# A change to a kernel

A Trainium2 kernel in Tile. Each change is traced through the code before it is run; then its result is given, and at the end why.

## The inputs

From the reference program:

~~~python
kernel_name = 'mk_seq_postln_d1_jaxref_r4_c802eb'
_drawn_inputs = setup_inputs
def setup_inputs(seed: int=0):
    np.random.seed(seed)
    _w = jnp.asarray
    def _L0_attn_setup():
        import jax, jax.numpy as jnp
        import numpy as np
        import math
        D_MODEL = 512
        NUM_HEADS = 16
        HEAD_DIM = D_MODEL // NUM_HEADS
        key = jax.random.key(seed)
        k_x, k_wqkv, k_bqkv, k_wo, k_bo = jax.random.split(key, 5)
        B, S = (2, 512)
        scale = 1.0 / math.sqrt(D_MODEL)
        return {'x': jax.random.normal(k_x, (B, S, D_MODEL), dtype=jnp.float32), 'w_qkv': jax.random.normal(k_wqkv, (3 * D_MODEL, D_MODEL), dtype=jnp.float32) * scale, 'b_qkv': jax.random.normal(k_bqkv, (3 * D_MODEL,), dtype=jnp.float32) * 0.01, 'w_out': jax.random.normal(k_wo, (D_MODEL, D_MODEL), dtype=jnp.float32) * scale, 'b_out': jax.random.normal(k_bo, (D_MODEL,), dtype=jnp.float32) * 0.01}
    _L0_attn_in = _L0_attn_setup()
    def _L0_ffn_setup():
        import jax, jax.numpy as jnp
        import numpy as np
        @jax.custom_vjp
        def ste_sign(x):
            return jnp.sign(x)
        def _ste_fwd(x):
            return (jnp.sign(x), None)
        def _ste_bwd(_, g):
            return (g,)
        ste_sign.defvjp(_ste_fwd, _ste_bwd)
        D_MODEL = 512
        D_HIDDEN = 2048
        key = jax.random.key(seed)
        k_x, k_up, k_dn = jax.random.split(key, 3)
        x = jax.random.normal(k_x, (2, 512, D_MODEL), dtype=jnp.float32)
        up_weight = jax.random.normal(k_up, (D_HIDDEN, D_MODEL), dtype=jnp.float32) * 0.02
        down_weight = jax.random.normal(k_dn, (D_MODEL, D_HIDDEN), dtype=jnp.float32) * 0.02
        up_scale = jnp.ones((D_HIDDEN,), dtype=jnp.float32)
        down_scale = jnp.ones((D_MODEL,), dtype=jnp.float32)
        output_scale = jnp.ones((1,), dtype=jnp.float32)
        return {'x': x, 'up_weight': up_weight, 'down_weight': down_weight, 'up_scale': up_scale, 'down_scale': down_scale, 'output_scale': output_scale}
    _L0_ffn_in = _L0_ffn_setup()
    _d = {'L0_attn_x': _L0_attn_in['x'], 'L0_attn_w_qkv': _L0_attn_in['w_qkv'], 'L0_attn_b_qkv': _L0_attn_in['b_qkv'], 'L0_attn_w_out': _L0_attn_in['w_out'], 'L0_attn_b_out': _L0_attn_in['b_out'], 'L0_ffn_up_weight': _L0_ffn_in['up_weight'], 'L0_ffn_down_weight': _L0_ffn_in['down_weight'], 'L0_ffn_up_scale': _L0_ffn_in['up_scale'], 'L0_ffn_down_scale': _L0_ffn_in['down_scale'], 'L0_ffn_output_scale': _L0_ffn_in['output_scale']}
    _x0 = _d['L0_attn_x']
    _d['L0_attn_x'] = jax.random.normal(jax.random.fold_in(jax.random.key(seed), 1), (2, 1024, 512), dtype=_x0.dtype)
    del _x0
    return _d
def setup_inputs(seed=0):
    import zlib
    import numpy as np
    out = dict(_drawn_inputs(seed))
    spreads = {'L0_ffn_up_scale': (1.0, 0.2), 'L0_ffn_down_scale': (1.0, 0.2)}
    factors = {'L0_attn_b_qkv': 6.112, 'L0_attn_b_out': 6.961}
    for name, (base, spread) in spreads.items():
        noise = np.random.default_rng([zlib.crc32(name.encode()), seed]).standard_normal(out[name].shape)
        drawn = base * np.exp(spread * noise) if base else spread * noise
        out[name] = jnp.asarray(drawn.astype(out[name].dtype))
    for name, factor in factors.items():
        out[name] = (out[name] * factor).astype(out[name].dtype)
    return out
~~~

## The kernel

This version passes the check below.

~~~python
import math
from contextlib import ExitStack
import concourse.bass as bass
import concourse.tile as tile
from concourse import mybir
from concourse.bass import ts
from concourse.masks import make_identity
from concourse._compat import with_exitstack
F32 = mybir.dt.float32
F32R = mybir.dt.float32r
AF = mybir.ActivationFunctionType
ALU = mybir.AluOpType
AX = mybir.AxisListType
PSUM = bass.MemoryType.PSUM
P = 128
EPS = 1e-5
MASKED = -3.0e38
@with_exitstack
def kernel_body(
    ctx: ExitStack,
    tc: tile.TileContext,
    x: bass.AP,
    xT: bass.AP,
    w_qkvT: bass.AP,
    b_qkvP: bass.AP,
    b_v: bass.AP,
    w_outT: bass.AP,
    b_out: bass.AP,
    up_wT: bass.AP,
    down_wT: bass.AP,
    up_scaleP: bass.AP,
    down_scale: bass.AP,
    output_scale: bass.AP,
    out: bass.AP,
    B: int,
    H: int,
):
    nc = tc.nc
    NT, D = x.shape
    F = up_wT.shape[1]
    S = NT // B
    HD = D // H
    NC = D // P
    HPC = P // HD
    NQ = S // P
    NFC = F // P
    TB = 512
    TPB = TB // P
    scale = 1.0 / math.sqrt(HD)
    NU = HPC
    const = ctx.enter_context(tc.tile_pool(name="const", bufs=1))
    ident = const.tile([P, P], F32, tag="ident", name="ident")
    make_identity(nc, ident)
    mask = const.tile([P, P], F32, tag="mask", name="mask")
    nc.gpsimd.memset(mask, 0.0)
    nc.gpsimd.affine_select(
        out=mask,
        in_=mask,
        compare_op=ALU.is_ge,
        fill=MASKED,
        base=0,
        pattern=[[-1, P]],
        channel_multiplier=1,
    )
    epst = const.tile([P, 1], F32, tag="eps", name="epst")
    nc.gpsimd.memset(epst, EPS)
    bqk = const.tile([P, b_qkvP.shape[1]], F32, tag="bqk", name="bqk")
    nc.gpsimd.dma_start(bqk, b_qkvP)
    ups = const.tile([P, NFC], F32, tag="ups", name="ups")
    nc.gpsimd.dma_start(ups, up_scaleP)
    osc = const.tile([P, 1], F32, tag="osc", name="osc")
    nc.gpsimd.dma_start(osc, output_scale.to_broadcast([P, 1]))
    bo = const.tile([P, D], F32, tag="bo", name="bo")
    nc.gpsimd.dma_start(bo, b_out.to_broadcast([P, D]))
    x1 = [const.tile([P, NQ, D], F32, tag=f"x1_{b}", name=f"x1_{b}") for b in range(B)]
    with ExitStack() as c1:
        right = c1.enter_context(ExitStack())
        wp = right.enter_context(tc.tile_pool(name="wqkv", bufs=2, side="right"))
        xp = right.enter_context(tc.tile_pool(name="xT", bufs=1, side="right"))
        hl = right.enter_context(tc.tile_pool(name="halves", bufs=1, side="right"))
        kq = c1.enter_context(tc.tile_pool(name="stacks", bufs=2))
        vp = c1.enter_context(tc.tile_pool(name="v", bufs=2))
        wop = c1.enter_context(tc.tile_pool(name="wout", bufs=1))
        pbuf = c1.enter_context(tc.tile_pool(name="probs", bufs=4))
        ptb = c1.enter_context(tc.tile_pool(name="probsT", bufs=4))
        sm = c1.enter_context(tc.tile_pool(name="small", bufs=6))
        rows = c1.enter_context(tc.tile_pool(name="rows", bufs=1))
        ap = c1.enter_context(tc.tile_pool(name="atT", bufs=1))
        p_sc = c1.enter_context(tc.tile_pool(name="p_sc", bufs=2, space=PSUM))
        p_t = c1.enter_context(tc.tile_pool(name="p_t", bufs=2, space=PSUM))
        p_o = c1.enter_context(tc.tile_pool(name="p_o", bufs=1, space=PSUM))
        p_f = c1.enter_context(tc.tile_pool(name="p_f", bufs=1, space=PSUM))
        load = {"DVE": 0.0, "ACT": 0.0}
        def evict(out, in_, n):
            cost = {"DVE": 60 + n / 0.96, "ACT": 170 + n / 1.2}
            e = min(load, key=lambda k: load[k] + cost[k])
            load[e] += cost[e]
            if e == "DVE":
                nc.vector.tensor_copy(out, in_)
            else:
                nc.scalar.copy(out, in_)
        xts, weights, made = {}, {}, {}
        def load_x(b):
            t = xp.tile([P, NC, S], F32, tag="xT", name=f"xT_{b}")
            for c in range(NC):
                for t0 in range(0, S, TB):
                    nc.sync.dma_start(
                        t[:, c, t0 : t0 + TB], xT[ts(c, P), b * S + t0 : b * S + t0 + TB]
                    )
            xts[b] = t
        def load_w(b, e):
            w = wp.tile([P, NC, 3, P], F32, tag="w", name=f"w_{b}_{e}")
            for n in (1, 0, 2):
                nc.scalar.dma_start(
                    w[:, :, n, :],
                    w_qkvT[:, n * D + e * P : n * D + (e + 1) * P].rearrange(
                        "(c p) f -> p c f", p=P
                    ),
                )
            weights[b, e] = w
        def project(b, e):
            if e == 0:
                load_x(b)
            load_w(b, e)
            xt, w = xts[b], weights.pop((b, e))
            stacks = []
            for n in (1, 0):
                hi = hl.tile([P, S], F32R, tag="hi", name=f"hi_{b}_{e}_{n}")
                lo = hl.tile([P, S], F32R, tag="lo", name=f"lo_{b}_{e}_{n}")
                for t0 in range(0, S, TB):
                    ps = p_f.tile([P, TB], F32, tag="f", name=f"ps_{b}_{e}_{n}_{t0}")
                    for c in range(NC):
                        nc.tensor.matmul(
                            ps,
                            lhsT=w[:, c, n, :],
                            rhs=xt[:, c, t0 : t0 + TB],
                            start=(c == 0),
                            stop=(c == NC - 1),
                        )
                        if c < NC - 1:
                            yield 4
                    full = hl.tile([P, TB], F32, tag="full", name=f"full_{b}_{e}_{n}_{t0}", bufs=2)
                    bias = bqk[:, n * NC + e : n * NC + e + 1]
                    if n == 0:
                        nc.vector.tensor_scalar(full, ps, bias, scale, ALU.add, ALU.mult)
                    else:
                        nc.scalar.activation(full, ps, AF.Identity, bias=bias)
                    h = hi[:, t0 : t0 + TB]
                    nc.gpsimd.tensor_copy(h, full)
                    nc.gpsimd.tensor_tensor(
                        lo[:, t0 : t0 + TB], full, h.bitcast(F32), ALU.subtract
                    )
                    yield 4
                st = kq.tile([P, NU, S], F32R, tag=f"st{n}", name=f"st_{b}_{e}_{n}")
                for g in range(4):
                    half = (hi, lo)[g % 2 if n else g // 2]
                    for u in range(NU):
                        nc.sync.dma_start(
                            st[ts(g, HD), u, :].bitcast(F32), half[ts(u, HD), :].bitcast(F32)
                        )
                stacks.append(st)
            v = vp.tile([P, NQ, P], F32, tag="v", name=f"v_{b}_{e}")
            for t0 in range(0, NQ, 4):
                ps = p_f.tile([P, 4, P], F32, tag="f", name=f"ps_{b}_{e}_v_{t0}")
                for t in range(4):
                    for c in range(NC):
                        nc.tensor.matmul(
                            ps[:, t, :],
                            lhsT=xt[:, c, ts(t0 + t, P)],
                            rhs=w[:, c, 2, :],
                            start=(c == 0),
                            stop=(c == NC - 1),
                        )
                        if (t, c) != (3, NC - 1):
                            yield 1
                evict(v[:, t0 : t0 + 4, :], ps, 4 * P)
                yield 1
            made[b, e] = (stacks[1], stacks[0], v)
        PROJECT = 2 * 2 * NC * 4 + NQ * NC
        wout = wop.tile([P, NC, D], F32, tag="wout", name="wout")
        class Unit:
            def __init__(self, b, e, i, heads):
                self.e, self.i, self.heads = e, i, heads
                self.n = f"{b}_{e}_{i}_{heads[0]}"
                self.N, self.W = (i + 1) * P, 2 * TB // len(heads)
                self.q4, self.k4, self.v = made[b, e]
            def scores(self):
                i, N, W, n, G = self.i, self.N, self.W, self.n, len(self.heads)
                sc = p_sc.tile([P, 2 * TB], F32, tag="sc", name=f"sc_{n}")
                for j, u in enumerate(self.heads):
                    for k0 in range(0, N, TB):
                        k1 = min(k0 + TB, N)
                        nc.tensor.matmul(
                            sc[:, j * W + k0 : j * W + k1],
                            lhsT=self.q4[:, u, ts(i, P)],
                            rhs=self.k4[:, u, k0:k1],
                            start=True,
                            stop=True,
                        )
                        if (j, k1) != (G - 1, N):
                            yield
                sc3 = sc.rearrange("p (g w) -> p g w", g=G)
                nc.vector.tensor_tensor(
                    sc3[:, :, ts(i, P)],
                    sc3[:, :, ts(i, P)],
                    mask[:, None, :].to_broadcast([P, G, P]),
                    ALU.add,
                )
                nm = sm.tile([P, G], F32, tag="nm", name=f"nm_{n}")
                nc.vector.tensor_reduce(nm, sc3[:, :, :N], AX.X, ALU.max, negate=True)
                pr = pbuf.tile([P, 2 * TB], F32, tag="pr", name=f"pr_{n}")
                sums = sm.tile([P, G], F32, tag="sums", name=f"sums_{n}")
                for j in range(G):
                    nc.scalar.activation(
                        pr[:, j * W : j * W + N],
                        sc[:, j * W : j * W + N],
                        AF.Exp,
                        bias=nm[:, j : j + 1],
                        accum_out=sums[:, j : j + 1],
                    )
                nc.vector.reciprocal(sums, sums)
                for j in range(G):
                    nc.gpsimd.tensor_scalar(
                        pr[:, j * W : j * W + N],
                        pr[:, j * W : j * W + N],
                        sums[:, j : j + 1],
                        1.0,
                        ALU.mult,
                        ALU.mult,
                    )
                self.pr = pr
                load["DVE"] += 400 + G * (P + N) / 0.96
                load["ACT"] += G * (390 + N / 1.2)
                yield
            def transposes(self):
                n, W = self.n, self.W
                blocks = [
                    j * W + k * P for j in range(len(self.heads)) for k in range(self.i + 1)
                ]
                pt = self.pt = ptb.tile([P, 8, P], F32, tag="pt", name=f"pt_{n}")
                for g in range(0, len(blocks), 4):
                    some = blocks[g : g + 4]
                    tp = p_t.tile([P, 4, P], F32, tag="tp", name=f"tp_{n}_{g}")
                    for k, at in enumerate(some):
                        nc.tensor.transpose(tp[:, k, :], self.pr[:, at : at + P], ident)
                        if k < len(some) - 1:
                            yield
                    m = len(some)
                    evict(pt[:, g : g + m, :], tp[:, :m, :], m * P)
                    yield
        class Step:
            def __init__(self, b, e, i, groups):
                self.b, self.e, self.i = b, e, i
                self.units = [Unit(b, e, i, g) for g in groups]
                self.cost = 128 * sum(len(g) for g in groups) * (i + 1)
            def values(self):
                b, e, i = self.b, self.e, self.i
                if self.units[0].heads[0] == 0:
                    po[b, e, i] = p_o.tile([P, P], F32, tag="po", name=f"po_{b}_{e}_{i}")
                to, v = po[b, e, i], self.units[0].v
                each = [
                    (u, x.pt, j * (i + 1))
                    for x in self.units
                    for j, u in enumerate(x.heads)
                ]
                for k in range(i + 1):
                    for u, pt, at in each:
                        nc.tensor.matmul(
                            to[ts(u, HD), :],
                            lhsT=v[:, k, ts(u, HD)],
                            rhs=pt[:, at + k, :],
                            start=(k == 0),
                            stop=(k == i),
                        )
                if self.units[-1].heads[-1] == NU - 1:
                    nc.vector.tensor_scalar(
                        atT[b][:, e, ts(i, P)],
                        po.pop((b, e, i)),
                        bqk[:, 2 * NC + e : 2 * NC + e + 1],
                        None,
                        ALU.add,
                    )
                    if e == NC - 1:
                        out_of_heads.append(output(b, i))
        po, atT, out_of_heads, mv = {}, {}, [], {}
        def output(b, i):
            xb = rows.tile([P, D], F32, tag="xb", name=f"xb_{b}_{i}")
            nc.sync.dma_start(xb, x[ts(b * NQ + i, P), :])
            nc.gpsimd.tensor_tensor(xb, xb, bo, ALU.add)
            yield 4
            py = p_f.tile([P, D], F32, tag="f", name=f"py_{b}_{i}")
            for c in range(NC):
                nc.tensor.matmul(
                    py,
                    lhsT=atT[b][:, c, ts(i, P)],
                    rhs=wout[:, c, :],
                    start=(c == 0),
                    stop=(c == NC - 1),
                )
                if c < NC - 1:
                    yield 4
            y = x1[b][:, i, :]
            nc.vector.tensor_tensor(y, py, xb, ALU.add)
            st = sm.tile([P, 6], F32, tag="st", name=f"st_{b}_{i}")
            nc.vector.bn_stats(st, y)
            nc.vector.bn_aggr(mv[b][:, i, :], st)
            if i == NQ - 1:
                m, yb = mv[b], x1[b]
                rs = sm.tile([P, NQ], F32, tag="rs", name=f"rs_{b}")
                nc.scalar.activation(rs, m[:, :, 1], AF.Sqrt, bias=epst)
                nc.vector.reciprocal(rs, rs)
                for t in range(NQ):
                    nc.vector.tensor_scalar(
                        yb[:, t, :],
                        yb[:, t, :],
                        m[:, t, 0:1],
                        rs[:, t : t + 1],
                        ALU.subtract,
                        ALU.mult,
                    )
            yield 4
        chunks = [(b, e) for b in range(B) for e in range(NC)]
        HALVES = {0: [[[0, 1, 2, 3]]], 1: [[[0, 1, 2, 3]]]}
        HALVES |= {i: [[[0, 1]], [[2, 3]]] for i in (2, 3)}
        HALVES |= {i: [[[0], [1]], [[2], [3]]] for i in range(4, NQ)}
        ALL = 128 * NU * NQ * (NQ + 1) / 2
        filler, owed = iter(()), 0.0
        def fill(budget):
            nonlocal owed
            owed += budget
            while owed > 0:
                if out_of_heads:
                    got = next(out_of_heads[0], None)
                    if got is None:
                        out_of_heads.pop(0)
                        continue
                else:
                    got = next(filler, None)
                    if got is None:
                        owed = 0.0
                        return
                owed -= got
        def between(first, second, budget):
            a, z = list(first), list(second)
            n = max(len(a), len(z), 1)
            done = [0, 0]
            for k in range(n):
                for s, gens in enumerate((a, z)):
                    want = (k + 1) * len(gens) // n
                    while done[s] < want:
                        gens[done[s]]()
                        done[s] += 1
                fill(budget / n)
        def products(gen, n):
            return [lambda: next(gen)] * n
        def run(step, before, budget):
            n = max(len(step.units) if step else 0, len(before.units) if before else 0)
            for k in range(n):
                a, z = [], []
                if step and k < len(step.units):
                    u = step.units[k]
                    a = products(u.scores(), len(u.heads) * (1 if u.N <= TB else 2))
                if before and k < len(before.units):
                    u = before.units[k]
                    z = products(u.transposes(), len(u.heads) * (u.i + 1))
                between(a, z, budget / n)
        for got in project(0, 0):
            pass
        nc.sync.dma_start(wout, w_outT.rearrange("(c p) e -> p c e", p=P))
        late = []
        for at, (b, e) in enumerate(chunks):
            if e == 0:
                atT[b] = ap.tile([P, NC, S], F32, tag="atT", name=f"atT_{b}")
                mv[b] = sm.tile([P, NQ, 2], F32, tag=f"mv{b}", name=f"mv_{b}", bufs=1)
            if at + 1 < len(chunks):
                filler = project(*chunks[at + 1])
            if at == 0:
                fill(0.3 * PROJECT)
            steps = [Step(b, e, i, g) for i in range(NQ) for g in HALVES[i]]
            for s in steps:
                run(s, late[-1] if late else None, PROJECT * s.cost / ALL)
                if len(late) == 2:
                    late.pop(0).values()
                late.append(s)
            fill(2 * PROJECT)
            owed = 0.0
        run(None, late[-1], 0)
        for s in late:
            s.values()
        for gen in out_of_heads:
            for got in gen:
                pass
        out_of_heads.clear()
    upp = ctx.enter_context(tc.tile_pool(name="up", bufs=1))
    up = [upp.tile([P, NC, TB], F32R, tag=f"up{g}", name=f"up{g}") for g in range(F // TB)]
    raw = ctx.enter_context(tc.tile_pool(name="raw", bufs=2))
    def load_signs(dst, src):
        w = raw.tile([P, NC, TB], F32, tag="raw", name="raw")
        nc.sync.dma_start(w, src.rearrange("(c p) f -> p c f", p=P))
        nc.scalar.activation(dst, w, AF.Sign)
    for g in range(F // TB):
        load_signs(up[g], up_wT[:, ts(g, TB)])
    dnp = ctx.enter_context(tc.tile_pool(name="down", bufs=1))
    xtp = ctx.enter_context(tc.tile_pool(name="x1T", bufs=2))
    hp = ctx.enter_context(tc.tile_pool(name="hid", bufs=4))
    op = ctx.enter_context(tc.tile_pool(name="outs", bufs=3))
    sm2 = ctx.enter_context(tc.tile_pool(name="small2", bufs=4))
    p_x = ctx.enter_context(tc.tile_pool(name="p_x", bufs=2, space=PSUM))
    p_u = ctx.enter_context(tc.tile_pool(name="p_u", bufs=2, space=PSUM))
    p_d = ctx.enter_context(tc.tile_pool(name="p_d", bufs=1, space=PSUM))
    dsc = dnp.tile([P, D], F32, tag="dsc", name="dsc")
    nc.gpsimd.dma_start(dsc, down_scale.to_broadcast([P, D]))
    NG = NFC // 4
    down = [dnp.tile([P, 4, D], F32R, tag=f"dn{g}", name=f"dn{g}") for g in range(NG)]
    def turn(tb):
        b, t0 = divmod(tb * TPB, NQ)
        hi = xtp.tile([P, NC, TB], F32R, tag="x1H", name=f"x1H_{tb}")
        lo = xtp.tile([P, NC, TB], F32R, tag="x1L", name=f"x1L_{tb}")
        for t in range(TPB):
            tp = p_x.tile([P, NC, P], F32, tag="tp", name=f"tpx_{tb}_{t}")
            for c in range(NC):
                nc.tensor.transpose(tp[:, c, :], x1[b][:, t0 + t, ts(c, P)], ident)
            nc.scalar.copy(hi[:, :, ts(t, P)], tp)
            nc.vector.tensor_tensor(
                lo[:, :, ts(t, P)], tp, hi[:, :, ts(t, P)].bitcast(F32), ALU.subtract
            )
        return hi, lo
    parts = turn(0)
    for g in range(NG):
        load_signs(down[g], down_wT[g * 4 * P : (g + 1) * 4 * P, :])
    BEHIND = 2
    for tb in range(NT // TB):
        b, t0 = divmod(tb * TPB, NQ)
        hi, lo = parts
        pds = [p_d.tile([P, D], F32, tag=f"pd{t}", name=f"pd_{tb}_{t}") for t in range(TPB)]
        hids = {}
        def second(f):
            hh, hl = hids.pop(f)
            for t in range(TPB):
                for n, h in enumerate((hh, hl)):
                    nc.tensor.matmul(
                        pds[t],
                        lhsT=h[:, ts(t, P)],
                        rhs=down[f // 4][:, f % 4, :],
                        start=(f == 0 and n == 0),
                        stop=(f == NFC - 1 and n == 1),
                    )
        for f in range(NFC):
            pu = p_u.tile([P, TB], F32, tag="pu", name=f"pu_{tb}_{f}")
            for c in range(NC):
                for n, xp in enumerate((hi, lo)):
                    nc.tensor.matmul(
                        pu,
                        lhsT=up[f // TPB][:, c, ts(f % TPB, P)],
                        rhs=xp[:, c, :],
                        start=(c == 0 and n == 0),
                        stop=(c == NC - 1 and n == 1),
                    )
            hf = hp.tile([P, TB], F32, tag="hf", name=f"hf_{tb}_{f}")
            nc.scalar.activation(hf, pu, AF.Relu, scale=ups[:, f : f + 1])
            hh = hp.tile([P, TB], F32R, tag="hh", name=f"hh_{tb}_{f}")
            nc.vector.tensor_copy(hh, hf)
            hl = hp.tile([P, TB], F32R, tag="hl", name=f"hl_{tb}_{f}")
            nc.vector.tensor_tensor(hl, hf, hh.bitcast(F32), ALU.subtract)
            hids[f] = hh, hl
            if f >= BEHIND:
                second(f - BEHIND)
        if tb + 1 < NT // TB:
            parts = turn(tb + 1)
        for f in range(NFC - BEHIND, NFC):
            second(f)
        for t in range(TPB):
            y = op.tile([P, D], F32, tag="y", name=f"y_{tb}_{t}")
            nc.vector.scalar_tensor_tensor(y, pds[t], osc, dsc, ALU.mult, ALU.mult)
            nc.gpsimd.tensor_tensor(y, y, x1[b][:, t0 + t, :], ALU.add)
            st = sm2.tile([P, 6], F32, tag="st", name=f"st2_{tb}_{t}")
            nc.vector.bn_stats(st, y)
            m = sm2.tile([P, 2], F32, tag="m", name=f"m2_{tb}_{t}")
            nc.vector.bn_aggr(m, st)
            rs = sm2.tile([P, 1], F32, tag="rs", name=f"rs2_{tb}_{t}")
            nc.scalar.activation(rs, m[:, 1:2], AF.Sqrt, bias=epst)
            nc.vector.reciprocal(rs, rs)
            nc.vector.tensor_scalar(y, y, m[:, 0:1], rs, ALU.subtract, ALU.mult)
            nc.sync.dma_start(out[ts(tb * TPB + t, P), :], y)
def kernel(
    L0_attn_x,
    L0_attn_w_qkv,
    L0_attn_b_qkv,
    L0_attn_w_out,
    L0_attn_b_out,
    L0_ffn_up_weight,
    L0_ffn_down_weight,
    L0_ffn_up_scale,
    L0_ffn_down_scale,
    L0_ffn_output_scale,
):
    import numpy as np
    import concourse.bacc as bacc
    from concourse.bass_utils import run_bass_kernel_spmd
    heads = 16
    x = np.asarray(L0_attn_x)
    B, S, D = x.shape
    x = x.reshape(B * S, D)
    b_qkv, up_scale = np.asarray(L0_attn_b_qkv), np.asarray(L0_ffn_up_scale)
    arrays = {
        "x": x,
        "xT": x.T,
        "w_qkvT": np.asarray(L0_attn_w_qkv).T,
        "b_qkvP": b_qkv.reshape(-1, P).T,
        "b_v": b_qkv[2 * D :].reshape(1, D),
        "w_outT": np.asarray(L0_attn_w_out).T,
        "b_out": np.asarray(L0_attn_b_out).reshape(1, D),
        "up_wT": np.asarray(L0_ffn_up_weight).T,
        "down_wT": np.asarray(L0_ffn_down_weight).T,
        "up_scaleP": up_scale.reshape(-1, P).T,
        "down_scale": np.asarray(L0_ffn_down_scale).reshape(1, D),
        "output_scale": np.asarray(L0_ffn_output_scale).reshape(1, 1),
    }
    arrays = {f"in_{k}": np.ascontiguousarray(a) for k, a in arrays.items()}
    nc = bacc.Bacc("TRN2", target_bir_lowering=False, num_devices=1)
    args = [
        nc.dram_tensor(k, a.shape, mybir.dt.from_np(a.dtype), kind="ExternalInput").ap()
        for k, a in arrays.items()
    ]
    args.append(nc.dram_tensor("out_0", x.shape, F32, kind="ExternalOutput").ap())
    with tile.TileContext(nc) as tc:
        kernel_body(tc, *args, B=B, H=heads)
    r = run_bass_kernel_spmd(nc, [arrays], core_ids=[0])
    return r.results[0]["out_0"].reshape(B, S, D)
~~~

## The check

Each version is built for the chip and then run in the instruction-level simulator with its race detector on. The run must end, and the outputs must be finite and agree with the reference within bounds. A version can fail by a data race, a semaphore race, a deadlock, NaN or inf, wrong values, a read of memory that it has not written, or a refusal by the build. The simulator fills memory that was never written with NaN and refuses most reads of bytes that still belong to an earlier tile. Tile gives a tile its slot at its first write; tiles of one tag take their slots in the order in which the code first writes them, while other ready work may be reordered; a deadlock over slots is found when the kernel is built. The race detector takes semaphore waits and drains, with what follows from them, as order. Queue order serves between TensorE's matmuls and transposes, except in the row-tile case below; on another engine it does not order a compute instruction's write after an earlier compute instruction's read, whatever the distance. It also counts as data races, when nothing orders them, two engines on one PSUM bank and 32-partition quadrant, reads included; two matmuls from different row tiles of one tiling mode into one bank and quadrant; and two Pool instructions in which different Q7 cores both read or both write the same 16 partitions, the cores being counted from each operand's start partition. A wait on an engine's compute instruction covers its earlier compute instructions. Most reads of SBUF or PSUM bytes last written under another tensor's name are refused, padding included.

## Change 1, to the kernel above

~~~diff
--- before.py
+++ after.py
@@ -74,6 +74,7 @@
     nc.gpsimd.dma_start(bo, b_out.to_broadcast([P, D]))
     x1 = [const.tile([P, NQ, D], F32, tag=f"x1_{b}", name=f"x1_{b}") for b in range(B)]
     with ExitStack() as c1:
+        c1.enter_context(tc.manual_schedule())
         right = c1.enter_context(ExitStack())
         wp = right.enter_context(tc.tile_pool(name="wqkv", bufs=2, side="right"))
         xp = right.enter_context(tc.tile_pool(name="xT", bufs=1, side="right"))
~~~

### Trace

1. There is one hunk with one added line, `c1.enter_context(tc.manual_schedule())`, the first statement inside `with ExitStack() as c1:`. It covers every pool and instruction of the attention phase. No tile, shape, index, tag, bank or semaphore is written differently. What can change is the order in which the covered instructions are issued. The body of `manual_schedule` is not printed. By its name, the order written in the code is taken as the schedule, and the following steps test that order.

2. The first question is whether the written order ever first writes a tile before the last access of the tile holding its slot. With free reordering, such a place is harmless as long as the older tile's remaining work does not itself wait for the new write: the new write waits while that work goes ahead. In written order on one queue, nothing can pass the waiting write.

3. `xT` has bufs=1. `xT_1` is loaded by `project(1, 0)`, the filler of chunk at=3. `xT_0` is last read in `project(0, 3)`, drained by `fill(2 * PROJECT)` at the end of chunk 2. `hi` and `lo` have bufs=1, and the DMAs into `st` precede the next n's `gpsimd.tensor_copy`. Both are in order.

4. `st1`, `st0` and `v` have bufs=2. Chunk at writes the stacks of at+1 into the slots of at-1, whose scores are all written earlier. `v` of at-1 is still read by two late steps, popped after the first two steps of chunk at. Their budget is 96*(512+1024)/18432 = 8, and the new `v` is first written after 64 units of the project. That closes it.

5. `po` has bufs=1: the halves of one (b, e, i) are popped in succession, and `tensor_scalar` reads the tile before the next i. `sc`, `tp`, `pr` and `pt` are written and read by units in sequence: a `pt` is read at most two steps later, two units per step, while `values()` of the oldest step precedes the transposes that need a fifth slot. The interleaving in `between` holds one unit of scores and one of transposes. No reversal appears.

6. `p_f` has bufs=1 and one tag "f", shared by `ps` of `project` and `py` of `output`. `fill` takes `next(out_of_heads[0], None)` before `next(filler, None)`, so an output can cut into a project. `project` yields inside its accumulation: `if c < NC - 1: yield 4`. Can `py` be written between two matmuls of one `ps`?

7. Chunk at=3: steps cost 512, 1024, 768, giving budgets 2.667, 5.333, 4. `output(0, 0)` is appended after the third step, at cumulative 12. The filler has had three advances, or four by rounding. Three leaves c=3 of the first `ps` unwritten; four completes it. This place is borderline in floating point.

8. Chunk at=4: `owed = 0.0` precedes it and the filler is `project(1, 1)`. `late` holds the two i=7 steps of (0, 3). Step 0 has budget 2.667, then the first half's `values()`. Step 1 has 5.333, cumulative 8, then the second half's `values()`, which appends `output(0, 7)`. At 4 per advance the filler has had two advances, or three by rounding. The matmuls c=0 and c=1, perhaps c=2, of `ps_1_1_1_0` are written; c=3, with `stop`, and its reader are not. Rounding cannot close this place.

9. The following fills serve the output first: one advance writes `xb`, the next writes `nc.tensor.matmul(py, ...)` with c=0. `py` needs the only "f" slot. That slot is released after `nc.scalar.activation(full, ps, ...)`, which needs matmul c=3 of `ps`, also on TensorE and written only after the whole output has finished. The Trainium skill's TensorE page says matmuls start and complete in program order and only LDWEIGHTS is pulled ahead. So `py` waits for `ps`, and `ps` stands behind `py`: a cycle.

10. Could another slot break it? PSUM is full: `sc` takes 2 tiles of 2 banks, `tp` 2, `po` 1, `f` 1, together 8, the count the Trainium skill's PSUM page gives. With bufs=1 the tag has no second slot anyway.

11. The forecast is a slot deadlock found at build, certain at chunk 4 and possibly already at chunk 3, provided the added context keeps the written order. The remaining doubt is the unprinted meaning of `manual_schedule`. No operand, value or initialisation fault was found, and waits for dependencies are still generated, so no race precedes it.

Verdict before the run: it deadlocks (chance of passing: 10 in 100).

### Result

The version deadlocked.

~~~text
DeadlockException: Deadlock detected!
Tile xb_0_1_2875 (needed by I-2876, InstDMACopy from kernel.py::289) is waiting for a slot of tag 'xb' of pool 'rows' (bufs=1); all of that tag's slots are held by xb_0_0_2733.
Tile py_0_0_2770 (needed by I-2771, InstMatmult from kernel.py::294) is waiting for a slot of tag 'f' of pool 'p_f' (bufs=1); all of that tag's slots are held by ps_1_0_1_0_2592.
If the tiles on a line above must be live at the same time, raise bufs= for their tag or give some of them another tag.
  line 527, in kernel: with tile.TileContext(nc) as tc:
~~~

## Trying a fix

Steps 7 and 9 found it: py_0_0 waits for tag 'f' (bufs=1), held by ps_1_0_1_0; xb_0_1 queues behind xb_0_0. Outputs must wait for closed projections. Likewise atT (bufs=1) needs output(0, 7) written before atT_1's first write; a second slot would cost 16 KiB.

~~~diff
--- before.py
+++ after.py
@@ -102,4 +102,5 @@
                 nc.scalar.copy(out, in_)
         xts, weights, made = {}, {}, {}
+        held = set()
         def load_x(b):
             t = xp.tile([P, NC, S], F32, tag="xT", name=f"xT_{b}")
@@ -131,4 +132,5 @@
                 for t0 in range(0, S, TB):
                     ps = p_f.tile([P, TB], F32, tag="f", name=f"ps_{b}_{e}_{n}_{t0}")
+                    held.add("f")
                     for c in range(NC):
                         nc.tensor.matmul(
@@ -152,4 +154,5 @@
                         lo[:, t0 : t0 + TB], full, h.bitcast(F32), ALU.subtract
                     )
+                    held.clear()
                     yield 4
                 st = kq.tile([P, NU, S], F32R, tag=f"st{n}", name=f"st_{b}_{e}_{n}")
@@ -164,4 +167,5 @@
             for t0 in range(0, NQ, 4):
                 ps = p_f.tile([P, 4, P], F32, tag="f", name=f"ps_{b}_{e}_v_{t0}")
+                held.add("f")
                 for t in range(4):
                     for c in range(NC):
@@ -176,4 +180,5 @@
                             yield 1
                 evict(v[:, t0 : t0 + 4, :], ps, 4 * P)
+                held.clear()
                 yield 1
             made[b, e] = (stacks[1], stacks[0], v)
@@ -257,4 +262,7 @@
             def values(self):
                 b, e, i = self.b, self.e, self.i
+                if (e, i) == (0, 0):
+                    while out_of_heads:
+                        fill(4)
                 if self.units[0].heads[0] == 0:
                     po[b, e, i] = p_o.tile([P, P], F32, tag="po", name=f"po_{b}_{e}_{i}")
@@ -331,5 +339,5 @@
             owed += budget
             while owed > 0:
-                if out_of_heads:
+                if out_of_heads and not held:
                     got = next(out_of_heads[0], None)
                     if got is None:
~~~

An output now starts only after the reader of ps is written, so no py stands inside a projection. Draining before values() of (1, 0, 0) puts the last atT_0 read before atT_1's first write; the filler stays below the 64 units at which v begins. No memory is added, and pr and pt fit their four slots. The remaining risk is the unprinted behaviour of manual_schedule, at its boundary with the second phase for instance. Chance of passing: 87 in 100.

The patched version passed the check.

The run confirms that the patched version builds and passes; it was not run on a chip. It does not show that the `atT` drain was needed, as neither part of the patch, `held` or the drain, was run alone. Against "no py stands inside a projection": an output still cuts into `project` wherever `held` is empty. The patch cures the fault, keeps `manual_schedule` and gives up switching to an output inside an open `ps`, and the spreading of the last output of batch 0 over later fills.

## Why change 1 failed

The message and the code give the rule: with one slot and the order of each queue fixed, a tile's last use must not stand behind its successor's first write, either on one queue or through other waits. The order is fixed per queue: the DMA into `xb_0_1` is reported as waiting too, though it is written after the `py_0_0` matmul that holds up TensorE. Before the change, reordering protected these lines, since the remaining `ps` work could go ahead of the waiting `py`. `atT_0` and `atT_1` likely fall under the same rule, though no run showed a deadlock there.

On a chip. The build stops while the instructions are being ordered, so no program exists and nothing reaches a chip.

The trace in hindsight. The forecast was right. Step 6 found the pair and step 9 the cycle. Step 7 left three or four advances open; the held `ps_1_0_1_0` shows three, so the build already stopped in chunk 3, and the chunk 4 case was not reached. The result also bears out the assumption that `manual_schedule` keeps the written order.

Steps 3 to 5 omit `atT`, bufs=1. In chunk 4 of the failing version, `values()` of (1, 0, 0) writes `atT_1` at 12 units, when `output(0, 7)` has had one or two advances; its last read of `atT_0` needs a fifth. The write is on VectorE and the read on TensorE, but the matmuls into `po_1_0_1`, written at 16 units and so before that read, wait for this same `tensor_scalar` to free the only `po` slot. That is likely a second deadlock, not run. The patched version excludes it by `while out_of_heads:` with `fill(4)` at the top of `values()`.

To carry over. When a change fixes the issue order of interleaved generators, list every tag that two of them share or that one writes anew while another still reads it, those with bufs=1 first. Check whether a switch can put a tile's last use behind the write that waits for its slot, on one queue or through other waits.
